# Pacing of the row scatters into the sorted DRAM buffer on the GpSimd queue, both MoE layers

A Trainium2 kernel in raw Bass, reviewed for correctness before it was run.

## The reference

~~~python
import numpy as np
import jax
import jax.numpy as jnp
def _softmax(x, axis=-1):
    return jax.nn.softmax(x, axis=axis)
def _gelu(x):
    return jax.nn.gelu(x, approximate=True)
def _silu(x):
    return jax.nn.silu(x)
def _sigmoid(x):
    return jax.nn.sigmoid(x)
def _layernorm(x, axis=-1, eps=1e-05):
    m = jnp.mean(x, axis=axis, keepdims=True)
    v = jnp.var(x, axis=axis, keepdims=True)
    return (x - m) / jnp.sqrt(v + eps)
def _scatter_add(tgt, idx, src, axis=0):
    return tgt.at[idx].add(src)
def _segment_sum(src, seg, n):
    return jax.ops.segment_sum(src, seg, n)
kernel_name = 'mk_xattn_ffn_d2_seqx_r8_a88123'
def setup_inputs(seed: int=0):
    np.random.seed(seed)
    _w = jnp.asarray
    def _rec_inputs():
        import jax
        import jax.numpy as jnp
        _rk = jax.random.key(seed)
        x = 7.22e-05 + 1 * jax.random.normal(jax.random.fold_in(_rk, 1), (32, 128, 128), jnp.float32)
        _lenS = 128 - jax.random.randint(jax.random.fold_in(_rk, 7), (32,), 0, max(1, 128 // 4) + 1, jnp.int32)
        _lenS2 = 77 - jax.random.randint(jax.random.fold_in(_rk, 8), (32,), 0, max(1, 77 // 4) + 1, jnp.int32)
        _ctx_1024P = jax.random.normal(jax.random.fold_in(_rk, 11), (32, 16, 128), jnp.float32)
        _ctx_1024c = jax.random.dirichlet(jax.random.fold_in(_rk, 511), 0.3 * jnp.ones((16,), jnp.float32), (32, 77))
        _ctx_1024t = jnp.einsum('bsk,bkd->bsd', _ctx_1024c, _ctx_1024P)
        _ctx_1024t = _ctx_1024t * jax.lax.rsqrt(jnp.mean(jnp.square(_ctx_1024t)) + 1e-12) * 0.953939
        ctx_1024 = 4.13588e-05 + 0.999923 * (_ctx_1024t + 0.3 * jax.random.normal(jax.random.fold_in(_rk, 611), (32, 77, 128), jnp.float32))
        return (x, ctx_1024)
    x, ctx_1024 = _rec_inputs()
    def _L0_xattn_setup():
        import jax, jax.numpy as jnp
        import numpy as np
        D_MODEL = 128
        N_HEAD = 16
        def _split_heads(x, n_head):
            B, S, D = x.shape
            return x.reshape(B, S, n_head, D // n_head).transpose(0, 2, 1, 3)
        key = jax.random.key(seed)
        ks = jax.random.split(key, 12)
        B, S, D = (4, 256, D_MODEL)
        scale = 1.0 / np.sqrt(D)
        inp = {'Q': jax.random.normal(ks[0], (B, S, D), jnp.float32), 'K': jax.random.normal(ks[1], (B, S, D), jnp.float32), 'V': jax.random.normal(ks[2], (B, S, D), jnp.float32), 'Wq': jax.random.normal(ks[3], (D, D), jnp.float32) * scale, 'bq': jax.random.normal(ks[4], (D,), jnp.float32) * scale, 'Wk': jax.random.normal(ks[5], (D, D), jnp.float32) * scale, 'bk': jax.random.normal(ks[6], (D,), jnp.float32) * scale, 'Wv': jax.random.normal(ks[7], (D, D), jnp.float32) * scale, 'bv': jax.random.normal(ks[8], (D,), jnp.float32) * scale, 'Wo': jax.random.normal(ks[9], (D, D), jnp.float32) * scale, 'bo': jax.random.normal(ks[10], (D,), jnp.float32) * scale}
        return inp
    _L0_xattn_all = _L0_xattn_setup()
    _L0_xattn_in = {k: v for k, v in _L0_xattn_all.items() if k in ('Wq', 'bq', 'Wk', 'bk', 'Wv', 'bv', 'Wo', 'bo')}
    del _L0_xattn_all
    def _L0_ffn_setup():
        import jax, jax.numpy as jnp
        import numpy as np
        B, S, H, DFF, E, K = (2, 256, 128, 256, 8, 2)
        def _moe(x, Wg, W1, b1, W2, b2, W3, b3):
            Bm, Sm, Hm = x.shape
            xt = x.reshape(-1, Hm)
            gout = xt @ Wg.T
            topv, topi = jax.lax.top_k(gout, K)
            w = jax.nn.softmax(topv, axis=-1)
            comb = jnp.einsum('tke,tk->te', jax.nn.one_hot(topi, E, dtype=x.dtype), w)
            g = jnp.einsum('th,efh->etf', xt, W1) + b1[:, None, :]
            v = jnp.einsum('th,efh->etf', xt, W2) + b2[:, None, :]
            h = jax.nn.silu(g) * v
            eo = jnp.einsum('etf,ehf->eth', h, W3) + b3[:, None, :]
            out = jnp.einsum('eth,te->th', eo, comb)
            return out.reshape(Bm, Sm, Hm)
        key = jax.random.key(seed)
        ks = jax.random.split(key, 8)
        sc_h = 1.0 / np.sqrt(H)
        sc_f = 1.0 / np.sqrt(DFF)
        x = jax.random.normal(ks[0], (B, S, H), dtype=jnp.float32)
        Wg = jax.random.uniform(ks[1], (E, H), jnp.float32, -sc_h, sc_h)
        W1 = jax.random.uniform(ks[2], (E, DFF, H), jnp.float32, -sc_h, sc_h)
        b1 = jax.random.uniform(ks[3], (E, DFF), jnp.float32, -sc_h, sc_h)
        W2 = jax.random.uniform(ks[4], (E, DFF, H), jnp.float32, -sc_h, sc_h)
        b2 = jax.random.uniform(ks[5], (E, DFF), jnp.float32, -sc_h, sc_h)
        W3 = jax.random.uniform(ks[6], (E, H, DFF), jnp.float32, -sc_f, sc_f)
        b3 = jax.random.uniform(ks[7], (E, H), jnp.float32, -sc_f, sc_f)
        return {'x': x, 'Wg': Wg, 'W1': W1, 'b1': b1, 'W2': W2, 'b2': b2, 'W3': W3, 'b3': b3}
    _L0_ffn_all = _L0_ffn_setup()
    _L0_ffn_in = {k: v for k, v in _L0_ffn_all.items() if k in ('Wg', 'W1', 'b1', 'W2', 'b2', 'W3', 'b3')}
    del _L0_ffn_all
    def _L1_xattn_setup():
        import jax, jax.numpy as jnp
        import numpy as np
        B, T, C, H = (4, 512, 128, 16)
        D = C // H
        def _heads(t):
            b, n, c = t.shape
            return t.reshape(b, n, H, D).transpose(0, 2, 1, 3)
        key = jax.random.key(seed)
        ks = jax.random.split(key, 10)
        s = 1.0 / np.sqrt(C)
        return {'x': jax.random.normal(ks[0], (B, T, C), jnp.float32), 'y': jax.random.normal(ks[1], (B, T, C), jnp.float32), 'Wq': jax.random.normal(ks[2], (C, C), jnp.float32) * s, 'bq': jnp.zeros((C,), jnp.float32), 'Wk': jax.random.normal(ks[3], (C, C), jnp.float32) * s, 'bk': jnp.zeros((C,), jnp.float32), 'Wv': jax.random.normal(ks[4], (C, C), jnp.float32) * s, 'bv': jnp.zeros((C,), jnp.float32), 'Wp': jax.random.normal(ks[5], (C, C), jnp.float32) * s, 'bp': jnp.zeros((C,), jnp.float32)}
    _L1_xattn_all = _L1_xattn_setup()
    _L1_xattn_in = {k: v for k, v in _L1_xattn_all.items() if k in ('Wq', 'bq', 'Wk', 'bk', 'Wv', 'bv', 'Wp', 'bp')}
    del _L1_xattn_all
    def _L1_ffn_setup():
        import jax, jax.numpy as jnp
        import numpy as np
        D_MODEL = 128
        HIDDEN = 512
        NUM_EXPERTS = 8
        TOP_K = 2
        NUM_SHARED = 2
        def _gelu(x):
            return jax.nn.gelu(x, approximate=False)
        key = jax.random.key(seed)
        ks = jax.random.split(key, 12)
        s = 0.02
        return {'x': jax.random.normal(ks[0], (2, 256, D_MODEL), dtype=jnp.float32), 'rW': jax.random.normal(ks[1], (D_MODEL, NUM_EXPERTS), dtype=jnp.float32) * s, 'rb': jnp.zeros((NUM_EXPERTS,), dtype=jnp.float32), 'W1': jax.random.normal(ks[2], (NUM_EXPERTS, D_MODEL, HIDDEN), dtype=jnp.float32) * s, 'b1': jnp.zeros((NUM_EXPERTS, HIDDEN), dtype=jnp.float32), 'W2': jax.random.normal(ks[3], (NUM_EXPERTS, HIDDEN, D_MODEL), dtype=jnp.float32) * s, 'b2': jnp.zeros((NUM_EXPERTS, D_MODEL), dtype=jnp.float32), 'sW1': jax.random.normal(ks[4], (NUM_SHARED, D_MODEL, HIDDEN), dtype=jnp.float32) * s, 'sb1': jnp.zeros((NUM_SHARED, HIDDEN), dtype=jnp.float32), 'sW2': jax.random.normal(ks[5], (NUM_SHARED, HIDDEN, D_MODEL), dtype=jnp.float32) * s, 'sb2': jnp.zeros((NUM_SHARED, D_MODEL), dtype=jnp.float32)}
    _L1_ffn_all = _L1_ffn_setup()
    _L1_ffn_in = {k: v for k, v in _L1_ffn_all.items() if k in ('rW', 'rb', 'W1', 'b1', 'W2', 'b2', 'sW1', 'sb1', 'sW2', 'sb2')}
    del _L1_ffn_all
    return {'x': x, 'ctx_1024': ctx_1024, 'L0_xattn_Wq': _L0_xattn_in['Wq'], 'L0_xattn_bq': _L0_xattn_in['bq'], 'L0_xattn_Wk': _L0_xattn_in['Wk'], 'L0_xattn_bk': _L0_xattn_in['bk'], 'L0_xattn_Wv': _L0_xattn_in['Wv'], 'L0_xattn_bv': _L0_xattn_in['bv'], 'L0_xattn_Wo': _L0_xattn_in['Wo'], 'L0_xattn_bo': _L0_xattn_in['bo'], 'L0_ffn_Wg': _L0_ffn_in['Wg'], 'L0_ffn_W1': _L0_ffn_in['W1'], 'L0_ffn_b1': _L0_ffn_in['b1'], 'L0_ffn_W2': _L0_ffn_in['W2'], 'L0_ffn_b2': _L0_ffn_in['b2'], 'L0_ffn_W3': _L0_ffn_in['W3'], 'L0_ffn_b3': _L0_ffn_in['b3'], 'L1_xattn_Wq': _L1_xattn_in['Wq'], 'L1_xattn_bq': _L1_xattn_in['bq'], 'L1_xattn_Wk': _L1_xattn_in['Wk'], 'L1_xattn_bk': _L1_xattn_in['bk'], 'L1_xattn_Wv': _L1_xattn_in['Wv'], 'L1_xattn_bv': _L1_xattn_in['bv'], 'L1_xattn_Wp': _L1_xattn_in['Wp'], 'L1_xattn_bp': _L1_xattn_in['bp'], 'L1_ffn_rW': _L1_ffn_in['rW'], 'L1_ffn_rb': _L1_ffn_in['rb'], 'L1_ffn_W1': _L1_ffn_in['W1'], 'L1_ffn_b1': _L1_ffn_in['b1'], 'L1_ffn_W2': _L1_ffn_in['W2'], 'L1_ffn_b2': _L1_ffn_in['b2'], 'L1_ffn_sW1': _L1_ffn_in['sW1'], 'L1_ffn_sb1': _L1_ffn_in['sb1'], 'L1_ffn_sW2': _L1_ffn_in['sW2'], 'L1_ffn_sb2': _L1_ffn_in['sb2']}
def reference(x, ctx_1024, L0_xattn_Wq, L0_xattn_bq, L0_xattn_Wk, L0_xattn_bk, L0_xattn_Wv, L0_xattn_bv, L0_xattn_Wo, L0_xattn_bo, L0_ffn_Wg, L0_ffn_W1, L0_ffn_b1, L0_ffn_W2, L0_ffn_b2, L0_ffn_W3, L0_ffn_b3, L1_xattn_Wq, L1_xattn_bq, L1_xattn_Wk, L1_xattn_bk, L1_xattn_Wv, L1_xattn_bv, L1_xattn_Wp, L1_xattn_bp, L1_ffn_rW, L1_ffn_rb, L1_ffn_W1, L1_ffn_b1, L1_ffn_W2, L1_ffn_b2, L1_ffn_sW1, L1_ffn_sb1, L1_ffn_sW2, L1_ffn_sb2):
    import jax
    import jax.numpy as jnp
    def _L0_xattn_ref(Q, K, V, Wq, bq, Wk, bk, Wv, bv, Wo, bo):
        import jax, jax.numpy as jnp
        import numpy as np
        D_MODEL = 128
        N_HEAD = 16
        def _split_heads(x, n_head):
            B, S, D = x.shape
            return x.reshape(B, S, n_head, D // n_head).transpose(0, 2, 1, 3)
        q = _split_heads(Q @ Wq.T + bq, N_HEAD)
        k = _split_heads(K @ Wk.T + bk, N_HEAD)
        v = _split_heads(V @ Wv.T + bv, N_HEAD)
        d_k = k.shape[-1]
        score = jnp.einsum('bhqd,bhkd->bhqk', q, k) / jnp.sqrt(jnp.float32(d_k))
        attn = jax.nn.softmax(score, axis=-1)
        out = jnp.einsum('bhqk,bhkd->bhqd', attn, v)
        B, H, S, dh = out.shape
        out = out.transpose(0, 2, 1, 3).reshape(B, S, H * dh)
        return out @ Wo.T + bo
    def _L0_ffn_ref(x, Wg, W1, b1, W2, b2, W3, b3):
        import jax, jax.numpy as jnp
        import numpy as np
        B, S, H, DFF, E, K = (2, 256, 128, 256, 8, 2)
        def _moe(x, Wg, W1, b1, W2, b2, W3, b3):
            Bm, Sm, Hm = x.shape
            xt = x.reshape(-1, Hm)
            gout = xt @ Wg.T
            topv, topi = jax.lax.top_k(gout, K)
            w = jax.nn.softmax(topv, axis=-1)
            comb = jnp.einsum('tke,tk->te', jax.nn.one_hot(topi, E, dtype=x.dtype), w)
            g = jnp.einsum('th,efh->etf', xt, W1) + b1[:, None, :]
            v = jnp.einsum('th,efh->etf', xt, W2) + b2[:, None, :]
            h = jax.nn.silu(g) * v
            eo = jnp.einsum('etf,ehf->eth', h, W3) + b3[:, None, :]
            out = jnp.einsum('eth,te->th', eo, comb)
            return out.reshape(Bm, Sm, Hm)
        return _moe(x, Wg, W1, b1, W2, b2, W3, b3)
    def _L1_xattn_ref(x, y, Wq, bq, Wk, bk, Wv, bv, Wp, bp):
        import jax, jax.numpy as jnp
        import numpy as np
        B, T, C, H = (4, 512, 128, 16)
        D = C // H
        def _heads(t):
            b, n, c = t.shape
            return t.reshape(b, n, H, D).transpose(0, 2, 1, 3)
        q = jax.nn.softmax(_heads(x @ Wq.T + bq), axis=-1)
        k = jax.nn.softmax(_heads(y @ Wk.T + bk), axis=-1)
        v = _heads(y @ Wv.T + bv)
        k_cumsum = jnp.sum(k, axis=-2, keepdims=True)
        D_inv = 1.0 / jnp.sum(q * k_cumsum, axis=-1, keepdims=True)
        kv = jnp.einsum('bhnd,bhne->bhde', k, v)
        out = q + jnp.einsum('bhnd,bhde->bhne', q, kv) * D_inv
        out = out.transpose(0, 2, 1, 3).reshape(x.shape[0], x.shape[1], C)
        return out @ Wp.T + bp
    def _L1_ffn_ref(x, rW, rb, W1, b1, W2, b2, sW1, sb1, sW2, sb2):
        import jax, jax.numpy as jnp
        import numpy as np
        D_MODEL = 128
        HIDDEN = 512
        NUM_EXPERTS = 8
        TOP_K = 2
        NUM_SHARED = 2
        def _gelu(x):
            return jax.nn.gelu(x, approximate=False)
        B, L, D = x.shape
        xf = x.reshape(-1, D)
        sh = _gelu(jnp.einsum('td,sdh->sth', xf, sW1) + sb1[:, None, :])
        shared = jnp.einsum('sth,shd->std', sh, sW2) + sb2[:, None, :]
        shared = shared.mean(axis=0)
        gates = xf @ rW + rb
        topk_vals, topk_idx = jax.lax.top_k(gates, TOP_K)
        topk_probs = jax.nn.softmax(topk_vals, axis=-1)
        onehot = topk_idx[:, :, None] == jnp.arange(NUM_EXPERTS)[None, None, :]
        w = jnp.sum(topk_probs[:, :, None] * onehot, axis=1)
        h = _gelu(jnp.einsum('td,edh->eth', xf, W1) + b1[:, None, :])
        y = jnp.einsum('eth,ehd->etd', h, W2) + b2[:, None, :]
        moe = jnp.einsum('te,etd->td', w, y)
        return (shared + moe).reshape(B, L, D)
    x = x + _L0_xattn_ref(_layernorm(x, axis=-1), ctx_1024, ctx_1024, L0_xattn_Wq, L0_xattn_bq, L0_xattn_Wk, L0_xattn_bk, L0_xattn_Wv, L0_xattn_bv, L0_xattn_Wo, L0_xattn_bo)
    x = x + _L0_ffn_ref(_layernorm(x, axis=-1), L0_ffn_Wg, L0_ffn_W1, L0_ffn_b1, L0_ffn_W2, L0_ffn_b2, L0_ffn_W3, L0_ffn_b3)
    x = x + _L1_xattn_ref(_layernorm(x, axis=-1), ctx_1024, L1_xattn_Wq, L1_xattn_bq, L1_xattn_Wk, L1_xattn_bk, L1_xattn_Wv, L1_xattn_bv, L1_xattn_Wp, L1_xattn_bp)
    x = x + _L1_ffn_ref(_layernorm(x, axis=-1), L1_ffn_rW, L1_ffn_rb, L1_ffn_W1, L1_ffn_b1, L1_ffn_W2, L1_ffn_b2, L1_ffn_sW1, L1_ffn_sb1, L1_ffn_sW2, L1_ffn_sb2)
    return x
_drawn_inputs = setup_inputs
def setup_inputs(seed=0):
    import zlib
    import numpy as np
    out = dict(_drawn_inputs(seed))
    spreads = {'L1_xattn_bq': (0.0, 0.571),
     'L1_xattn_bk': (0.0, 2.0),
     'L1_xattn_bv': (0.0, 0.1),
     'L1_xattn_bp': (0.0, 0.1),
     'L1_ffn_rb': (0.0, 0.1),
     'L1_ffn_b1': (0.0, 0.592),
     'L1_ffn_b2': (0.0, 0.1),
     'L1_ffn_sb1': (0.0, 0.589),
     'L1_ffn_sb2': (0.0, 0.1)}
    factors = {'L0_xattn_bq': 2.891, 'L0_xattn_bk': 64.0, 'L0_ffn_b1': 8.0, 'L0_ffn_b2': 8.0}
    for name, (base, spread) in spreads.items():
        noise = np.random.default_rng([zlib.crc32(name.encode()), seed]).standard_normal(out[name].shape)
        drawn = base * np.exp(spread * noise) if base else spread * noise
        out[name] = jnp.asarray(drawn.astype(out[name].dtype))
    for name, factor in factors.items():
        out[name] = (out[name] * factor).astype(out[name].dtype)
    return out
~~~

## The kernel before

This version passed the check below.

Parts that the change does not touch are left out, as marked.

~~~python
import numpy as np
import concourse.bass as bass
from concourse import mybir
from contextlib import ExitStack
F32 = mybir.dt.float32
F32R = mybir.dt.float32r
BF16 = mybir.dt.bfloat16
F16 = mybir.dt.float16
I32 = mybir.dt.int32
ALU = mybir.AluOpType
ACT = mybir.ActivationFunctionType
AX = mybir.AxisListType
P = 128
NT = 32
NK = 77
H = 16
DH = P // H
HG = 4
NG = H // HG
E = 8
TOPK = 2
NSH = 2
NPAIR = NT * TOPK
BLK = 256
NB = (NPAIR * P + E * (BLK - 1)) // BLK
F0, F1 = 256, 512
UP = 512
# ... lines 28 to 32 left out
WSC = NSH * B1 + NSH * NC1 + NSH
WMAX = max(W0C, W1C)
NWB = 3
GT = 4
NGRP = NT // GT
POOL_GROUP = 1
ZR = 6
SCALE = float(1.0 / np.sqrt(np.float32(DH)))
EPS = 1e-5
BIG = 3.0e38
K_ID = 0
K_TRI = K_ID + P
K_PAIR = K_TRI + P
K_SAME = K_PAIR + P
K_BD = K_SAME + P
K_H16 = K_BD + P
K_H4 = K_H16 + H
K_REV = K_H4 + HG
K_LT = K_REV + E
K_LE = K_LT + E * E
K_TILE = K_LE + E * E
K_N = K_TILE + NB
# ... lines 55 to 100 left out
def build(nc, a, out):
    ctx = ExitStack()
    with ctx:
        sems = {}
        def S(name):
            if name not in sems:
                sems[name] = ctx.enter_context(nc.semaphore(name))
            return sems[name]
        def sb(name, shape, dt=F32):
            return ctx.enter_context(nc.sbuf_tensor(name, shape, dt))
# ... lines 111 to 138 left out
        taken = [0]
        def lent(rows, cols_):
            at = taken[0]
            taken[0] += cols_
            assert taken[0] <= NT * (P + H)
            return kvm_all[0:rows, at:at + cols_]
        kf = [lent(P, NK) for i in range(2)]
        kblk = [sb(f"kblk{i}", [P, HG, NK]) for i in range(2)]
# ... lines 147 to 171 left out
        qsT = [k_[:].rearrange("p h k -> p (h k)")[:, 0:P] for k_ in kblk]
        yg = [sb(f"yg{i}", [P, TOPK, P]) for i in range(2)]
        idx = [sb(f"idx{i}", [P, TOPK], I32) for i in range(2)]
        lg = sb("lg", [P, NT, E])
        lg2 = wide[2][:, 0:NT * E].rearrange("p (t e) -> p t e", e=E)
        eqs = wide[2][:, NT * E:2 * NT * E].rearrange("p (t e) -> p t e", e=E)
        top = sb("top", [P, TOPK, NT])
        first = sb("first", [P, TOPK, NT])
        oh = sb("oh", [P, NT, TOPK, E], BF16)
        delta = sb("delta", [P, NT])
        exd = sb("exd", [P, NT])
        wsum = sb("wsum", [P, NT])
        gate = sb("gate", [P, NT, TOPK])
        csum = sb("csum", [P, 4, P], BF16)
        cnt = sb("cnt", [P, E])
        cnt_i = sb("cnt_i", [P, E], I32)
        til_i = sb("til_i", [P, E], I32)
        til = sb("til", [P, E])
        tmp64 = sb("tmp64", [P, 2, E, E])
        t_start = sb("t_start", [P, E])
        t_end = sb("t_end", [P, E])
        row0 = sb("row0", [P, E])
        posn = wide[3][:].rearrange("p (c e) -> p c e", e=E)
        slot = sb("slot", [P, NPAIR])
        slot_i = sb("slot_i", [P, NPAIR], I32)
        ecmp = sb("ecmp", [1, NB, E])
        eacc = sb("eacc", [1, NB])
        e_i = sb("e_i", [1, NB], I32)
        xr = [sb(f"xr{i}", [P, 2, P]) for i in range(NWB)]
        xT = [sb(f"xT{i}", [P, BLK]) for i in range(2)]
        hg = [sb(f"hg{i}", [P, NC0, BLK]) for i in range(2)]
        hT = [sb(f"hT{i}", [P, NC1, BLK]) for i in range(2)]
        yT = [sb(f"yT{i}", [P, BLK]) for i in range(2)]
        ysb = [sb(f"ysb{i}", [P, 2, P]) for i in range(2)]
        xeT_all = sb("xeT_all", [P, NT * P])
        hS = [sb(f"hS{i}", [P, GT * P]) for i in range(4)]
        yS = [sb(f"yS{i}", [P, GT * P]) for i in range(2)]
        yg = yg + [sb(f"yg{i}", [P, TOPK, P]) for i in range(2, 4)]
        bank = [ctx.enter_context(nc.psum_tensor(f"bank{i}", [P, 512], F32)) for i in range(8)]
        xs_dram = nc.dram_tensor("xs_sorted", (NB * BLK, P), F32).ap()
        ys_dram = nc.dram_tensor("ys_sorted", (NB * BLK, P), F32).ap()
        block = ctx.enter_context(nc.Block())
        def split_count(t, gr):
            if gr == POOL_GROUP:
                return S("p_split_pool"), t.n + 1
            return S("p_split"), (NG - 1) * t.n + gr - (gr > POOL_GROUP) + 1
        def split_exps(eng, ops, t, gr):
            eng.wait_ge(S("exp_done"), NG * t.n + gr + 1)
            after(eng, S("pv_done"), NG * (t.n - 1) + gr + 1)
            ops.tensor_tensor(p_lo[gr][:], pT[gr], p_hi[gr][:], ALU.subtract).then_inc(split_count(t, gr)[0], 1)
        def by_head(ap):
            return ap.rearrange("p (h d) -> p h d", d=DH)
        def chunk(w, c, n):
            return w[:, c * n:(c + 1) * n]
        @block.sync
        def _(sp):
            sp.dma_start(cst[:], a["cst"]).then_inc(S("cst_in"), 16)
            sp.dma_start(x_sb[:, 0:2, :], a["x"][0:2].rearrange("b s d -> s b d")).then_inc(S("x_in0"), 16)
            def weights(l, names, router):
                for i, n in enumerate(names):
                    sp.dma_start(wa[:, 4 * l + i, :], a[n]).then_inc(S(f"wa_in{l}"), 16)
                sp.dma_start(wr[:, l, :], a[router]).then_inc(S(f"wa_in{l}"), 16)
            def biases(l, first, names):
                for i, n in enumerate(names):
                    sp.dma_start(bias[:, first + i, :], a[n].partition_broadcast(P)).then_inc(S(f"bias_in{l}"), 16)
            weights(0, ("wq0", "wk0", "wv0", "wo0"), "wr0")
            for i, n in enumerate(("bq0", "bk0")):
                sp.dma_start(qk_col[:, i:i + 1], a[n].rearrange("(p o) -> p o", o=1)).then_inc(S("bias_in0"), 16)
            biases(0, 0, ("bv0", "bo0"))
            def second_loads():
                sp.dma_start(x_sb[:, 2:NT, :], a["x"][2:NT].rearrange("b s d -> s b d")).then_inc(S("x_in"), 16)
                sp.dma_start(w_sh[:], a["ws"]).then_inc(S("ws_in"), 16)
            def later_loads(part):
                if part == 0:
                    weights(1, ("wq1", "wk1", "wv1", "wp1"), "wr1")
                    biases(1, 2, ("bq1", "bk1", "bv1", "bp1"))
                    sp.dma_start(rb[:], a["rb"].partition_broadcast(P)).then_inc(S("bias_in1"), 16)
                    sp.wait_ge(S("zeros_set"), 1)
                else:
                    for r in range(0, NB * BLK, ZR * P):
                        sp.dma_start(xs_dram[r:r + ZR * P, :].rearrange("(p r) d -> p r d", r=ZR), zeros[:])\
                            .then_inc(S("xs_zeroed"), 16)
            def context(l, t, done):
                after(sp, S(done), t.n - 1)
                sp.dma_start(ctxT[t.par][:, 0:NK], a["ctxT"][bass.ds(t.n, 1)].rearrange("o d k -> d (o k)"))\
                    .then_inc(S(f"ctx_in{l}{t.par}"), 16)
            def first_loads(u, live):
                if live(1):
                    context(0, u + 1, "v_done")
                if isinstance(u.n, int) and u.n <= 2:
                    if u.n < 0:
                        second_loads()
                    elif u.n < 2:
                        later_loads(u.n)
            def routed(l):
                wsrc = a[f"w{l}"]
                wc = (W0C, W1C)[l]
                def block_weights(u):
                    after(sp, S("yT_ready"), u - NWB + 1)
                    b = u - l * NB
                    e = sp.value_load(e_i[0:1, b:b + 1], min_val=0, max_val=E - 1)
                    sp.dma_start(w_blk[u % NWB][:, 0:wc], wsrc[bass.ds(e, 1)].rearrange("o p c -> p (o c)"))\
                        .then_inc(S(f"w_in{u % NWB}"), 16)
                def block_rows(u):
                    after(sp, S("xT_done"), u - NWB + 1)
                    r = (u - l * NB) * BLK
                    sp.dma_start(xr[u % NWB][:], xs_dram[r:r + BLK, :].rearrange("(p t) d -> p t d", t=2))\
                        .then_inc(S(f"xr_in{u % NWB}"), 16)
                def block_out(u):
                    sp.wait_ge(S("y_ready"), u + 1)
                    r = (u - l * NB) * BLK
                    sp.dma_start(ys_dram[r:r + BLK, :].rearrange("(p t) d -> p t d", t=2), ysb[u % 2][:])\
                        .then_inc(S(f"y_out{u % 2}"), 16)
                sp.wait_ge(S("emap"), l + 1)
                u0, u1 = l * NB, (l + 1) * NB
                for u in range(u0, u0 + NWB):
                    block_weights(u)
                sp.wait_ge(S(f"rows{l}"), TOPK * 16 * NT)
                for u in range(u0, u0 + NWB):
                    block_rows(u)
                for u in range(u0, u1):
                    if u + NWB < u1:
                        block_rows(u + NWB)
                        block_weights(u + NWB)
                    block_out(u)
                sp.wait_ge(S("y_out0"), 16 * ((u1 + 1) // 2))
                sp.wait_ge(S("y_out1"), 16 * (u1 // 2))
                sp.sem_inc(S("ys_all"), 1)
            sweep(sp, NT, 1, 0, first_loads)
            sp.wait_ge(S("v_done"), NT)
            sweep(sp, NT, 0, 0, lambda u, live: context(1, u, "kc_done"))
            routed(0)
            routed(1)
            def store(u, live):
                sp.wait_ge(S("x_final"), u.n + 1)
                sp.dma_start(out[bass.ds(u.n, 1)].rearrange("o s d -> s (o d)"),
                             x_sb[:, bass.ds(u.n, 1), :].rearrange("p o d -> p (o d)")).then_inc(S("stored"), 16)
            sweep(sp, NT, 0, 0, store)
            sp.wait_ge(S("stored"), 16 * NT)
        @block.gpsimd
        def _(pool):
            g = nc.gpsimd
            g.memset(zeros[:], 0.0).then_inc(S("zeros_set"), 1)
            g.memset(half_neg[:], -0.5).then_inc(S("pool_const"), 1)
            for i in range(2):
                g.memset(vpart[i][:, :, 0, DH:DH + 1], 1.0).then_inc(S("pool_const"), 1)
                g.memset(vpart[i][:, :, 1:3, DH:DH + 1], 0.0).then_inc(S("pool_const"), 1)
                g.memset(qz[i][:], 0.0).then_inc(S("pool_const"), 1)
                g.memset(ctxT[i][:, NK:P], 0.0).then_inc(S("pool_const"), 1)
            pool.wait_ge(S("pool_const"), 9)
            pool.wait_ge(S("bias_in0"), 16 * 4)
            pool.wait_ge(S("cst_in"), 16)
            def inverse_std(tag, w, t):
                pool.wait_ge(S(f"{tag}_var"), t.n + 1)
                apart(pool, S("pool_apart"))
                g.tensor_scalar(vareps[w][t.par][:], meanv[w][t.par][:, 1:2], EPS, None, ALU.add)\
                    .then_inc(S(f"{tag}_eps"), 1)
                pool.wait_ge(S(f"{tag}_eps"), t.n + 1)
                g.tensor_tensor(rstd[w][t.par][:], vareps[w][t.par][:], half_neg[:], ALU.pow)\
                    .then_inc(S(f"{tag}_rstd"), 1)
            def residual_bias(l, b, normed, t):
                pool.wait_ge(S(normed), t.n + 1)
                xt = x_sb[:, bass.ds(t.n, 1), :].rearrange("p o d -> p (o d)")
                g.tensor_tensor(xt, xt, bias[:, b, :], ALU.add).then_inc(S(f"x_bias{l}"), 1)
            def attention0(u, live):
                if live(-1):
                    split_exps(pool, g, u + -1, 1)
                if live(-2):
                    t = u + -2
                    pool.wait_ge(S("o_raw0"), t.n + 1)
                    after(pool, S("ox_done"), t.n - 1)
                    g.tensor_tensor(o[t.par][:], oraw[t.par][:], bias[:, 0, :], ALU.add).then_inc(S("o_ready0"), 1)
                if live(-3):
                    inverse_std("lne0", 1, u + -3)
                if live(1):
                    t = u + 1
                    pool.wait_ge(S("kf_ready"), t.n + 1)
                    after(pool, S("s_done"), NG * (t.n - 1))
                    g.tensor_tensor(kblk[t.par][:], kf[t.par][:].unsqueeze(1).to_broadcast([P, HG, NK]),
                                    cst[:, K_H4:K_REV].unsqueeze(2).to_broadcast([P, HG, NK]), ALU.mult)\
                        .then_inc(S("kblk_ready"), 1)
                if live(0):
                    pool.wait_ge(S("v_rest"), u.n + 1)
                    after(pool, S("pv_done"), NG * (u.n - 1))
                    apart(pool, S("pool_apart"))
                    vr = vrest[u.par][:].rearrange("k (h d) -> k h d", d=DH)
                    g.tensor_copy(vpart[u.par][:, :, 1, 0:DH], vr).then_inc(S("v_part2"), 1)
                    pool.wait_ge(S("v_part2"), u.n + 1)
                    g.tensor_tensor(vpart[u.par][:, :, 2, 0:DH], vr, vpart[u.par][:, :, 1, 0:DH], ALU.subtract)\
                        .then_inc(S("v_ready"), 1)
                if live(2):
                    inverse_std("ln0", 0, u + 2)
                if live(-1):
                    residual_bias(0, 1, "xn_ready0", u + -1)
            sweep(pool, NT, 2, 3, attention0)
            def scatter(l):
                pool.wait_ge(S("slots"), l + 1)
                pool.wait_ge(S(f"xn_kept{l}"), NT)
                if l == 0:
                    for i in range(2):
                        g.memset(qkv[i][:, 3 * P:3 * P + 1], 1.0).then_inc(S("v_ones"), 1)
                    pool.wait_ge(S("xs_zeroed"), 16 * (NB * BLK // (ZR * P)))
                for t in range(NT):
                    for c in range(TOPK):
                        g.indirect_dma_start(xs_dram, bass.IndirectOffsetOnAxis(
                            ap=slot_i[:, TOPK * t + c:TOPK * t + c + 1], axis=0), xn_sb[:, t, :], None)\
                            .then_inc(S(f"rows{l}"), 16)
            def gather(l, t, bufs):
                after(pool, S(("combined0", "x_final")[l]), t.n - bufs + 1)
                for c in range(TOPK):
                    g.indirect_dma_start(yg[t.n % bufs][:, c, :], None, ys_dram, bass.IndirectOffsetOnAxis(
                        ap=slot_i[:, TOPK * t.n + c:TOPK * t.n + c + 1], axis=0))\
                        .then_inc(S(f"yg_in{l}{t.n % bufs}"), 16)
            scatter(0)
            pool.wait_ge(S("ys_all"), 1)
            pool.wait_ge(S("bias_in1"), 16 * 5)
            def attention1(u, live):
                if live(4):
                    gather(0, u + 4, 2)
                if live(0):
                    residual_bias(1, 5, "xn_ready1", u)
                if live(3):
                    inverse_std("ln1", 0, u + 3)
                if live(-1):
                    inverse_std("lne1", 1, u + -1)
            unrolled(NT, 4, 2, attention1)
            scatter(1)
            pool.wait_ge(S("ys_all"), 2)
            for t in range(NT):
                gather(1, Tile(0, t), 4)
        @block.scalar
        def _(act):
            s_ = nc.scalar
            act.wait_ge(S("bias_in0"), 16 * 4)
            act.wait_ge(S("pool_const"), 9)
            def copy_out(dst, src):
                return s_.activation(dst, src, ACT.Copy)
            def keep_expert_input(l, t):
                act.wait_ge(S(f"xe_ready{l}"), t.n + 1)
                copy_out(xn_sb[:, bass.ds(t.n, 1), :].rearrange("p o d -> p (o d)"), xe[t.par][:])\
                    .then_inc(S(f"xn_kept{l}"), 1)
            def attention0(u, live):
                def exps(t, gr):
                    G = NG * t.n + gr
                    src = bank[2 + gr % 2][0:NK, :].rearrange("k (h q) -> k h q", h=HG)
                    act.wait_ge(S("t_done"), G + 1)
                    after(act, *split_count(t + -1, gr))
                    s_.activation(pT[gr], src, ACT.Exp, scale=SCALE)
                    after(act, S("pv_done"), G - NG + 1)
                    s_.activation(p_hi[gr][:], src, ACT.Exp, scale=SCALE).then_inc(S("exp_done"), 1)
                if live(-1):
                    exps(u + -1, 2)
                if live(1):
                    t = u + 1
                    act.wait_ge(S("kx_done"), t.n + 1)
                    after(act, S("qT_done"), t.n - 1)
                    copy_out(xnT[t.par][:], bank[4][:, 0:P]).then_inc(S("xnT_ready0"), 1)
                    after(act, S("kblk_ready"), t.n - 1)
                    s_.activation(kf[t.par][:], bank[4][:, P:P + NK], ACT.Identity, bias=qk_col[:, 1:2])\
                        .then_inc(S("kf_ready"), 1)
                if live(0):
                    act.wait_ge(S("v_done"), u.n + 1)
                    after(act, S("pv_done"), NG * (u.n - 1))
                    copy_out(vpart[u.par][:, :, 0, 0:DH], bank[4][0:NK, 2 * P:3 * P].rearrange("k (h d) -> k h d", d=DH))\
                        .then_inc(S("v_part1"), 1)
                if live(-1):
                    exps(u + -1, 3)
                if live(-2) or live(-4):
                    w = u + -2
                    c = slice(0 if live(-2) else P, 2 * P if live(-4) else P)
                    act.wait_ge(S("ox_done"), w.n + 1)
                    after(act, S("pl_done"), w.n - 1)
                    copy_out(oxT[w.par][:, c], bank[7][:, c]).then_inc(S("ox_ready"), 1)
                if live(0):
                    exps(u, 0)
                if live(1):
                    t = u + 1
                    act.wait_ge(S("qT_done"), t.n + 1)
                    after(act, S("s_done"), NG * (t.n - 1))
                    for gr in range(NG):
                        r = slice(32 * gr, 32 * gr + 32)
                        last = s_.activation(qz[t.par][r, gr, :], bank[4][r, 3 * P:4 * P], ACT.Identity,
                                             bias=qk_col[r, 0:1])
                    last.then_inc(S("qT_ready"), 1)
                if live(0):
                    exps(u, 1)
                if live(-4):
                    keep_expert_input(0, u + -4)
            sweep(act, NT, 1, 4, attention0)
            def gate_exp(l):
                act.wait_ge(S("delta"), l + 1)
                s_.activation(exd[:], delta[:], ACT.Exp).then_inc(S("exd"), 1)
            def routed(l):
                nc_ = (NC0, NC1)[l]
                nu = UP // P
                bcol = (B0, B1)[l]
                def up(u):
                    k, w = u % 2, w_blk[u % NWB]
                    for c in range(nc_):
                        src = chunk(bank[2 * k + c // 2], c % 2, BLK)
                        act.wait_ge(S("up_done"), 2 * u + c // 2 + 1)
                        if l == 0:
                            after(act, S("h_ready"), NC0 * (u - 2) + c + 1)
                            s_.activation(hg[k][:, c, :], src, ACT.Silu, bias=w[:, bcol + c:bcol + c + 1])\
                                .then_inc(S("silu_done"), 1)
                        else:
                            after(act, S("down_done"), u - 1)
                            s_.activation(hT[k][:, c, :], src, ACT.Gelu, bias=w[:, bcol + c:bcol + c + 1])\
                                .then_inc(S("h_ready"), 1)
                def down(u):
                    act.wait_ge(S("down_done"), u + 1)
                    after(act, S("yT_done"), u - 1)
                    w = w_blk[u % NWB]
                    yb = bcol + nu if l == 0 else bcol + nc_
                    s_.activation(yT[u % 2][:], bank[4 + u % 2][:, 0:BLK], ACT.Identity, bias=w[:, yb:yb + 1])\
                        .then_inc(S("yT_ready"), 1)
                u0, u1 = l * NB, (l + 1) * NB
                for u in range(u0, u1 + 1):
                    if u < u1:
                        up(u)
                    if u > u0:
                        down(u - 1)
            def shared_half(first):
                n = NSH * NC1
                def down(g):
                    act.wait_ge(S("sdown_step"), n * (g + 1))
                    after(act, S("sT_done"), g - 1)
                    s_.activation(yS[g % 2][:], bank[4 + g % 2][:], ACT.Identity, bias=sb2[:], scale=1.0 / NSH)\
                        .then_inc(S("sy_ready"), 1)
                for g in range(first, first + NGRP // 2):
                    for c in range(n):
                        i = n * g + c
                        act.wait_ge(S("sup_done"), i + 1)
                        after(act, S("sdown_step"), i - 3)
                        col = NSH * B1 + c
                        s_.activation(hS[i % 4][:], bank[i % 4][:], ACT.Gelu, bias=w_sh[:, col:col + 1])\
                            .then_inc(S("sh_ready"), 1)
                        if c == 2 and g > first:
                            down(g - 1)
                down(first + NGRP // 2 - 1)
            gate_exp(0)
            def context1(u, live):
                act.wait_ge(S("c_sub"), u.n + 1)
                after(act, S("c_soft"), u.n - 1)
                s_.activation(fexp[u.par][:, P:2 * P], fsub[u.par][:, P:2 * P], ACT.Exp).then_inc(S("c_exp"), 1)
            sweep(act, NT, 0, 0, context1)
            routed(0)
            def attention1(u, live):
                if live(0):
                    act.wait_ge(S("f_sub"), u.n + 1)
                    after(act, S("f_soft"), u.n - 1)
                    s_.activation(fexp[u.par][:, 0:P], fsub[u.par][:, 0:P], ACT.Exp).then_inc(S("f_exp"), 1)
                if live(0):
                    act.wait_ge(S("qsT_done"), u.n + 1)
                    after(act, S("num_done"), u.n - 1)
                    after(act, S("oT_ready1"), u.n - 1)
                    copy_out(qsT[u.par][:], bank[3][:, 0:P]).then_inc(S("qsT_ready"), 1)
                if live(-2):
                    t = u + -2
                    act.wait_ge(S("xeT_done1"), t.n + 1)
                    copy_out(xeT_all[:, t.n * P:(t.n + 1) * P], bank[7][:, 0:P]).then_inc(S("xeT_ready1"), 1)
                if live(2):
                    t = u + 2
                    act.wait_ge(S("xnT_done1"), t.n + 1)
                    after(act, S("q1_done"), t.n - 1)
                    copy_out(xnT[t.par][:], bank[0][:, 0:P]).then_inc(S("xnT_ready1"), 1)
                if live(-2):
                    keep_expert_input(1, u + -2)
            unrolled(NT, 2, 2, attention1)
            gate_exp(1)
            act.wait_ge(S("sb2_ready"), 1)
            shared_half(0)
            routed(1)
            shared_half(NGRP // 2)
        @block.vector
        def _(dve):
            v = nc.vector
            dve.wait_ge(S("cst_in"), 16)
            v.tensor_copy(tri[:], cst[:, K_TRI:K_PAIR]).then_inc(S("dve_const"), 1)
            v.tensor_copy(pairm[:], cst[:, K_PAIR:K_SAME]).then_inc(S("dve_const"), 1)
            v.tensor_copy(same[:], cst[:, K_SAME:K_BD]).then_inc(S("dve_const"), 1)
            v.memset(ones_b[:], 1.0).then_inc(S("dve_const"), 1)
            dve.wait_ge(S("bias_in0"), 16 * 4)
            dve.wait_ge(S("pool_const"), 9)
            def xt(t):
                return x_sb[:, bass.ds(t.n, 1), :].rearrange("p o d -> p (o d)")
            def ln_stats(tag, w, t):
                apart(dve, S("dve_apart"))
                v.bn_stats(stats[w][t.par][:], xt(t)).then_inc(S(f"{tag}_stats"), 1)
            def ln_var(tag, w, t):
                dve.wait_ge(S(f"{tag}_stats"), t.n + 1)
                apart(dve, S("dve_apart"))
                v.bn_aggr(meanv[w][t.par][:], stats[w][t.par][:]).then_inc(S(f"{tag}_var"), 1)
            def ln_apply(tag, w, t, dst):
                dve.wait_ge(S(f"{tag}_rstd"), t.n + 1)
                return v.tensor_scalar(dst, xt(t), meanv[w][t.par][:, 0:1], rstd[w][t.par][:],
                                       ALU.subtract, ALU.mult)
            def expert_input(l, t):
                after(dve, S(f"xeT_done{l}"), t.n - 1)
                after(dve, S(f"xn_kept{l}"), t.n - 1)
                ln_apply(f"lne{l}", 1, t, xe[t.par][:]).then_inc(S(f"xe_ready{l}"), 1)
            def attention0(u, live):
                def score(gr):
                    return bank[gr % 2][:, 0:HG * NK].rearrange("q (h k) -> q h k", h=HG)
                def score_max(gr):
                    dve.wait_ge(S("s_done"), NG * u.n + gr + 1)
                    v.reduce_max(smax[gr % 2][:], score(gr), AX.X).then_inc(S("s_max"), 1)
                def score_sub(gr):
                    G = NG * u.n + gr
# ... lines 581 to 659 left out
            def route(l):
# ... lines 661 to 670 left out
                src = lg
                for c in range(TOPK):
                    link(v.reduce_max(top[:, c, :], src[:], AX.X))
                    link(v.tensor_tensor(eqs[:], src[:], over_e(top[:, c, :]), ALU.is_equal))
# ... lines 675 to 892 left out
        def _(pe):
# ... lines 894 to 901 left out
            def attention0(u, live):
                def scores(gr):
                    G = NG * u.n + gr
# ... lines 905 to 910 left out
                def turns(t, gr):
                    G = NG * t.n + gr
# ... lines 913 to 1154 left out
def kernel(**inputs):
# ... lines 1156 to 1182 left out
    aps = {k[3:]: nc.dram_tensor(k, v.shape, mybir.dt.from_np(v.dtype), kind="ExternalInput").ap()
           for k, v in arrays.items()}
    out = nc.dram_tensor("out", (NT, P, P), F32, kind="ExternalOutput").ap()
# ... lines 1186 to 1189 left out
~~~

## The change

The scatter stage sends each token tile twice, once per chosen expert, into `xs_sorted` by indirect DMA, 64 transfers per layer. The new version paces the GpSimd queue. Before transfer i is issued, the engine waits until the layer's `rows` semaphore shows i-1 completed transfers, so about two are outstanding and descriptor generation does not run far ahead. The transfers, their indices and the final completion count that SP waits for stay as they were.

~~~diff
--- before.py
+++ after.py
@@ -372,8 +372,9 @@
                         g.memset(qkv[i][:, 3 * P:3 * P + 1], 1.0).then_inc(S("v_ones"), 1)
                     pool.wait_ge(S("xs_zeroed"), 16 * (NB * BLK // (ZR * P)))
                 for t in range(NT):
                     for c in range(TOPK):
+                        after(pool, S(f"rows{l}"), 16 * (TOPK * t + c - 1))
                         g.indirect_dma_start(xs_dram, bass.IndirectOffsetOnAxis(
                             ap=slot_i[:, TOPK * t + c:TOPK * t + c + 1], axis=0), xn_sb[:, t, :], None)\
                             .then_inc(S(f"rows{l}"), 16)
             def gather(l, t, bufs):
~~~

## The check

The check is the build for the chip, then a run in the instruction-level simulator with its race detector on. The run must end, and the outputs must be finite and agree with the reference within bounds. The ways it can end:

A. it passes
B. a data race: two accesses to the same memory (SBUF, PSUM or DRAM) that nothing orders, a PSUM bank conflict among them
C. a semaphore race: a wait that different increments can meet, or an increment or clear that is not ordered with a wait and can change what the wait sees
D. deadlock or hang: instructions wait on each other for ever, whether the build finds the cycle, the simulator stops, or the run times out
E. NaN or inf turns up in an output or on the way
F. wrong values: finite, but they differ from the reference by more than the check allows
G. a read of memory that was never written or still holds another tile's data, or an access out of bounds
H. the build refuses the kernel: no space, an operand or instruction that the hardware rules do not allow, or a check of the builder such as low-precision accumulation
I. the chip stops the program with an error

## The review, before the run

**What the new line does.** `after(pool, S(f"rows{l}"), 16 * (TOPK * t + c - 1))` stands before scatter i = 2t + c. The body of `after` is not shown. Calls such as `after(sp, S(done), t.n - 1)` imply that it skips or trivially passes counts of zero or less. So i = 0 asks for -16 and i = 1 asks for 0, and neither blocks. The first real wait is at i = 2, for 16; the last is at i = 63, for 992.

**Deadlock.** At wait i, GpSimd has already issued i transfers worth 16·i increments, and the wait asks for 16·(i-1). No other engine has to act for it to be met. SP's `sp.wait_ge(S(f"rows{l}"), TOPK * 16 * NT)` still asks for 1024 = 64·16. `rows0` and `rows1` are separate, so the second layer starts from zero. Safe.

**Data.** Sources `xn_sb[:, t, :]` are covered by `pool.wait_ge(S(f"xn_kept{l}"), NT)`. Indices are covered by `pool.wait_ge(S("slots"), l + 1)`. The zero fill of `xs_dram` in layer 0 is covered by the full `xs_zeroed` count: NB = 39, so 9984 rows / 768 = 13 transfers. Readers of `xs_dram` wait for the full `rows` total. The change moves no bytes and adds no operand, so shapes, dtypes, uninitialised reads and numerics stay as in the passing version.

**Semaphore meaning: the doubtful place.** Before the change, `rows{l}` was waited on only at its total, where every issued transfer must have landed. The new waits are partial.

- At i = 2, transfers 0 and 1 are both issued with nothing between them, because the wait at i = 1 is for 0. `rows` ≥ 16 can be met by transfer 0, by transfer 1, or by a mix of partial engine increments.
- At i = 3 the threshold is 32 with 48 increments issued. Any two of transfers 0, 1 and 2 meet it.
- In general the wait is one whole transfer short of what is outstanding, so it never identifies which transfer finished. Nor does it strictly cap the queue at two unfinished transfers, since several can be partly complete.

Being on one GpSimd queue does not cure this. The Trainium skill's page "DMA: Bandwidth & Descriptors" says that a transfer is spread over up to 16 engines which finish independently. It adds that a later transfer's increments can fill an earlier one's threshold on a shared semaphore, and it advises one semaphore per in-flight slot.

The rest of the kernel keeps to that rule:

- `w_in{u % NWB}`, `xr_in{u % NWB}`, `y_out{u%2}`, `ctx_in{l}{t.par}` and `yg_in{l}{t.n%bufs}` are each split by slot. The next use of a slot is held behind its consumer.
- `bias_in0`, `xs_zeroed` and `stored` are waited on only at their full totals.
- `p_split_pool` is kept apart from `p_split`, so two engines' increments do not mix in one count.

In the visible code, the new wait is the only one on a DMA semaphore below the number already issued.

**Does it matter that nothing depends on the wait?** No buffer is reused on its strength, so values would be right whichever transfer met it. A race detector that judges semaphores looks at the wait and at the unordered increments, not at the use made of the result. The +16 of transfer 1 is unordered with the wait for 16. The remaining way to pass is that the detector treats transfers of one software queue as completing in order, or ignores a wait that protects nothing. No visible line of this kernel relies on either.

**Least trust.** The wait at t = 1, c = 0 in `scatter(0)`: 16 requested, 32 outstanding, two possible sources. A sound form would wait for all 16·i, or alternate two semaphores by parity and wait on the one belonging to transfer i-2.

Chances: A 0.20, B 0.03, C 0.72, D 0.02, E 0.00, F 0.01, G 0.00, H 0.01, I 0.01.

Forecast: C.

## The result

The version failed with a semaphore race.

~~~text
SemaphoreRace: Pool (I-2028) waits for semaphore $121 rows0 >= 16, which can be met by Pool (I-2022) (incremented it to 16) and also by Pool (I-2025) (incremented it to 32): on hardware the wait may pass after either.
~~~

## The repair

A later version passed the same check. Against the failing version:

~~~diff
--- before.py
+++ after.py
@@ -366,20 +366,21 @@
             sweep(pool, NT, 2, 3, attention0)
             def scatter(l):
                 pool.wait_ge(S("slots"), l + 1)
                 pool.wait_ge(S(f"xn_kept{l}"), NT)
                 if l == 0:
                     for i in range(2):
                         g.memset(qkv[i][:, 3 * P:3 * P + 1], 1.0).then_inc(S("v_ones"), 1)
                     pool.wait_ge(S("xs_zeroed"), 16 * (NB * BLK // (ZR * P)))
                 for t in range(NT):
+                    if t % 2 == 0:
+                        after(pool, S(f"rows{l}"), TOPK * 16 * t)
                     for c in range(TOPK):
-                        after(pool, S(f"rows{l}"), 16 * (TOPK * t + c - 1))
                         g.indirect_dma_start(xs_dram, bass.IndirectOffsetOnAxis(
                             ap=slot_i[:, TOPK * t + c:TOPK * t + c + 1], axis=0), xn_sb[:, t, :], None)\
                             .then_inc(S(f"rows{l}"), 16)
             def gather(l, t, bufs):
                 after(pool, S(("combined0", "x_final")[l]), t.n - bufs + 1)
                 for c in range(TOPK):
                     g.indirect_dma_start(yg[t.n % bufs][:, c, :], None, ys_dram, bass.IndirectOffsetOnAxis(
                         ap=slot_i[:, TOPK * t.n + c:TOPK * t.n + c + 1], axis=0))\
                         .then_inc(S(f"yg_in{l}{t.n % bufs}"), 16)
~~~

## Why

**The fault.** The added line `after(pool, S(f"rows{l}"), 16 * (TOPK * t + c - 1))` stands before each scatter. Every scatter adds 16 to the same semaphore through `.then_inc(S(f"rows{l}"), 16)`. Number the scatters i = 2t + c. Before scatter i, GpSimd has issued i transfers, worth 16·i. The wait asks for 16·(i - 1), one whole transfer less.

**How the message comes about**, in layer 0:

- i = 0 asks for -16 and i = 1 asks for 0, so neither holds anything back. Scatters 0 and 1 go out with no wait on completion between them.
- i = 2, which is t = 1, c = 0, asks for 16 while 32 has been issued.

A threshold of 16 on `rows0` fits only this trip, since 2t + c - 1 = 1. The message names the same three parties. I-2022, which "incremented it to 16", is the first scatter. I-2025, which took it to 32, is the second. I-2028 is the wait. The two transfers are not ordered against each other, so the count of 16 can come from either, and the wait does not say which one has landed.

The same shape recurs at every later trip. At i = 3 the wait asks for 32 of 48, and at i = 63 for 992 of 1008. Layer 1 repeats it on `rows1`. The message reports only the first instance.

The final wait, `sp.wait_ge(S(f"rows{l}"), TOPK * 16 * NT)`, is not at fault. It asks for 1024, which is all 64 transfers. The version before the change had that wait on `rows{l}` and passed.

**The repair.** It deletes the partial wait and puts `after(pool, S(f"rows{l}"), TOPK * 16 * t)` before the inner loop, under `if t % 2 == 0:`. Before tile t, GpSimd has issued 2t transfers, worth 32·t, and the wait asks for exactly 32·t:

- t = 0 asks for 0.
- t = 2 asks for 64 of 64.
- t = 30 asks for 960 of 960.

No further increment can be issued until GpSimd passes the wait. The threshold is therefore reached only when every earlier transfer has given its full 16, in whatever order they finish. The wait has one meaning, and the later version passed the check.

This is a cure, not a silencing. The pacing remains, and it is now exact: at most four transfers are outstanding, and all four must land before the next four go out.

The part that removes the race is the full count. The test `if t % 2 == 0:` only sets the batch size. A full wait at every t would by the same arithmetic also be unambiguous, with two outstanding (not run). Dropping the pacing returns to the version that passed before.

**What is not settled.** The runs give no timings, so they do not show what the pacing costs or gains. The body of `after` is left out. That it does not block at zero or below is inferred from its other uses, and it agrees with the message, where two increments precede the first reported wait.

## On a chip

Probably no wrong values: nothing is reused on the strength of this wait, and SP reads `xs_dram` only after the full 1024, so an early pass would merely loosen the pacing; this rests on the code. The ambiguity itself is real on the chip, since the Trainium skill's page "DMA: Bandwidth & Descriptors" reports that a later transfer's engine completions can fill an earlier one's count on a shared semaphore, with stale data read in one trn2 test whose data did depend on such a wait.

## The review in hindsight

The forecast was right, and so was the place. The deciding step was "At i = 2, transfers 0 and 1 are both issued with nothing between them, because the wait at i = 1 is for 0". It set the threshold of 16 against the 32 issued, and the tool reported exactly that wait and those two increments. Separating the harmlessness of the wait for the data from its meaning for the checker was also sound, and the first proposed form, waiting for all 16·i, is the principle of the repair.

There are two small flaws. The review listed `y_out{u%2}` among the slots whose "next use of a slot is held behind its consumer". The visible `block_out` waits only for `y_ready`, and the writer of `ysb` is in lines left out, so that could not be checked. The second proposed form, two semaphores by parity, would also need SP's wait on `rows{l}` to be split, which the review did not say.

## What to carry to other kernels

When a change adds a wait to a semaphore that several DMAs in flight share, compare the threshold with the increments issued by then. If it is lower, and no earlier wait orders the transfers that could make up the count, different transfers can meet it; here the checker objected although no data hangs on the wait. Issuing the transfers from one queue does not order their completions. To throttle, let the issuing engine wait for the full issued count at batch boundaries before anything more is issued on that semaphore, or follow the skill's advice of one semaphore per slot in flight.
